# A change to a kernel

A Trainium2 kernel in Tile for eight cores. Each change is traced through the code before it is run; then its result is given, and at the end why.

## The inputs

From the reference program:

~~~python
kernel_name = 'mk_macaron_d1_jaxref_r2_cab18e'
~~~

The reference program's inputs, by name, type and shape, before any split over the cores:

~~~text
L0_attn_inp: bfloat16 [4, 2048, 512]
L0_attn_W_in: bfloat16 [512, 2048]
L0_attn_conv_w: bfloat16 [4, 1, 1024]
L0_attn_conv_b: bfloat16 [1024]
L0_attn_W_x: bfloat16 [1024, 32]
L0_attn_W_dt: bfloat16 [1024, 1024]
L0_attn_b_dt: bfloat16 [1024]
L0_attn_W_out: bfloat16 [1024, 512]
L0_attn_A: bfloat16 [1024, 16]
L0_attn_D: bfloat16 [1024]
L0_ffn_W_r: bfloat16 [512, 512]
L0_ffn_W_k: bfloat16 [512, 512]
L0_ffn_W_v: bfloat16 [512, 512]
L0_ffn_mu_r: bfloat16 [512]
L0_ffn_mu_k: bfloat16 [512]
~~~

## The kernel

This version passes the check below. Lines that stand in the diff are not repeated here, as marked.

~~~python
import numpy as np
import concourse.bass as bass
import concourse.tile as tile
from concourse import mybir
from concourse.libnrt import PhysicalAddress
from concourse.kernels.custom_comms.operand import DstId, remote_transfer
F32 = mybir.dt.float32
BF16 = mybir.dt.bfloat16
ACT = mybir.ActivationFunctionType
ALU = mybir.AluOpType
DR = bass.MemoryType.DRAM
PS = bass.MemoryType.PSUM
T = 2048
FCH = [(0, 512), (512, 512), (1024, 512), (1536, 256), (1792, 256)]
MCH = [(0, 384), (384, 512), (896, 512), (1408, 384), (1792, 256)]
NF, NM = len(FCH), len(MCH)
def y_pieces(c):
    s, n = MCH[c]
    out = []
    for f, (fs, fn) in enumerate(FCH):
        h = fn // 2
        for r in range(2):
            a, b = max(s, fs + r * h), min(s + n, fs + r * h + h)
            if a < b:
                out.append((f, r, a - s, a - fs - r * h, b - a))
    return out
NS = 16
def input_shard_spec():
    return {
        "L0_attn_inp": (("core_a", "core_b"), None, None),
        "L0_attn_conv_w": (None, None, "hbm"),
        "L0_attn_conv_b": ("hbm",),
        "L0_attn_W_dt": (None, "hbm"),
        "L0_attn_b_dt": ("hbm",),
        "L0_attn_A": ("hbm", None),
        "L0_attn_D": ("hbm",),
    }
def kernel(tc, ins, outs):
    K(tc, ins, outs).run()
class K:
    def __init__(self, tc, ins, outs):
        self.tc, self.nc, self.ins, self.out = tc, tc.nc, ins, outs[0]
    def run(self):
        tc, nc = self.tc, self.nc
        from contextlib import ExitStack
        with ExitStack() as st:
            pool = lambda name, bufs, **k: st.enter_context(tc.tile_pool(name=name, bufs=bufs, **k))
# ... lines 48 to 59 stand in the diff
            self.y_d = [d.tile([2, 128, 4, n // 2], BF16, name=f"yd{f}") for f, (s, n) in enumerate(FCH)]
            self.h_d = [d.tile([128, 4], BF16, name=f"hd{c}") for c in range(NF)]
            self.o_d = [d.tile([8, 128, (n // 256) * 512], BF16, name=f"od{c}") for c, (s, n) in enumerate(FCH)]
            self.res_d = [d.tile([n // 2, 512], F32, name=f"res{f}") for f, (s, n) in enumerate(FCH)]
            self.ct_d = [d.tile([NS, n], BF16, name=f"ctd{c}") for c, (s, n) in enumerate(MCH)]
            shared = [t[:] for t in self.xh_d + self.u_d + self.y_d + self.h_d + self.o_d]
            nsem = NF + NM + NM + NF + NF
            with tc.collective(replica_groups=[list(range(8))], shared_outs=shared, sems=nsem) as cc:
                self.cc = cc
# ... lines 69 to 92 stand in the diff
            me = arm.pa.phys
            rank = arm.logical % 2
            tr = []
            for dst_rank in range(2):
                sds = make(rank, dst_rank)
                pa = PhysicalAddress.from_phys((me & ~1) | ((me & 1) ^ rank ^ dst_rank))
                for i, sd in enumerate(sds):
                    e = 8 // len(sds)
                    tr.append(remote_transfer(
                        dst_ids=[DstId(rid=pa.rid, pnc=pa.pnc)],
                        dma_engine_mask=((1 << e) - 1) << (8 * dst_rank + e * i),
                        remote_sem=(sem[dst_rank] if isinstance(sem, tuple) else sem).sem,
# ... lines 105 to 111 stand in the diff
        idf = c.tile([128, 128], F32, name="idf")
        nc.sync.dma_start(idf[:], nc.inline_tensor(ident_np, name="ident_f")[:])
        self.idb = c.tile([128, 128], BF16, name="idb")
        nc.vector.tensor_copy(self.idb[:], idf[:])
        rm = c.tile([128, 1], F32, name="rmask")
        rtab = nc.inline_tensor(np.repeat(np.arange(8) % 2, 128).astype(np.float32).reshape(8, 128, 1), name="rtab")
        nc.sync.dma_start(rm[:], rtab[bass.ds(self.pid, 1), :, :].rearrange("a p f -> (a p) f"))
# ... lines 119 to 124 stand in the diff
            if dt is BF16:
                return t
# ... lines 127 to 136 stand in the diff
            else:
                w1 = c.tile([128, 4, 512], BF16, name=f"w{nm}1")
                w2 = c.tile([128, 4, 512], BF16, name=f"w{nm}2")
# ... lines 140 to 146 stand in the diff
                    nc.vector.tensor_scalar(wt[:, k, :], ps[:], 0.25, None, ALU.mult)
                else:
# ... lines 149 to 154 stand in the diff
        Win = ins["L0_attn_W_in"]
        self.wx_in = mat(c.tile([128, 4, 512], BF16, name="winx"), Win[:, bass.ds(r * 512, 512)].rearrange("(k p) m -> p k m", p=128))
        self.wz_in = mat(c.tile([128, 4, 512], BF16, name="winz"), Win[:, bass.ds(r * 512 + 1024, 512)].rearrange("(k p) m -> p k m", p=128))
        self.wdt = mat(c.tile([128, 8, 512], BF16, name="wdt"), ins["L0_attn_W_dt"][:, :].rearrange("(k p) m -> p k m", p=128))
        self.wxp = mat(c.tile([128, 8, 32], BF16, name="wxp"), ins["L0_attn_W_x"][:, :].rearrange("(k p) m -> p k m", p=128))
        self.wout = mat(c.tile([128, 8, 512], BF16, name="wout"), ins["L0_attn_W_out"][:, :].rearrange("(k p) m -> p k m", p=128))
        ab = mat(c.tile([128, 4, NS], BF16, name="Ab"), ins["L0_attn_A"][:, :].rearrange("(k p) s -> p k s", p=128))
        self.A = c.tile([128, 4, NS], F32, name="Af")
        nc.vector.tensor_copy(self.A[:], ab[:])
        self.bdt = vec("L0_attn_b_dt", 4)
        self.cb = vec("L0_attn_conv_b", 4)
        Df = vec("L0_attn_D", 4)
        cwb = c.tile([128, 4, 4], BF16, name="cwb")
        for j in range(4):
            nc.sync.dma_start(cwb[:, j, :], ins["L0_attn_conv_w"][j, 0, :].rearrange("(k p) -> p k", p=128))
        cw = c.tile([128, 4, 4], F32, name="cw")
        nc.vector.tensor_copy(cw[:], cwb[:])
        self.cdiag = c.tile([128, 4, 4, 128], BF16, name="cdiag")
        self.ddiag = c.tile([128, 4, 128], BF16, name="ddiag")
        for ct in range(4):
            for j in range(4):
                nc.vector.tensor_scalar(self.cdiag[:, ct, j, :], self.idb[:], cw[:, j, ct:ct + 1], None, ALU.mult)
            nc.vector.tensor_scalar(self.ddiag[:, ct, :], self.idb[:], Df[:, ct:ct + 1], None, ALU.mult)
# ... lines 178 to 396 stand in the diff
        z4 = self.zero4
# ... lines 398 to 444 stand in the diff
~~~

## The check

Each version is built for the chip and then run in the instruction-level simulator with its race detector on. The run must end, and the outputs must be finite and agree with the reference within bounds. A version can fail by a data race, a semaphore race, a deadlock, NaN or inf, wrong values, a read of memory that it has not written, or a refusal by the build. The simulator fills memory that was never written with NaN and refuses most reads of bytes that still belong to an earlier tile. Tile gives a tile its slot at its first write; tiles of one tag take their slots in the order in which the code first writes them, while other ready work may be reordered; a deadlock over slots is found when the kernel is built.

## Change 1, to the kernel above

~~~diff
--- before.py
+++ after.py
@@ -48,12 +48,11 @@
             self.cst = pool("cst", 1)
             self.w = pool("work", 2)
             self.dram = pool("dram", 1, space=DR)
-            self.pmm = pool("pmm", 3, space=PS)
+            self.pm = {"A": pool("pmA", 2, space=PS), "B": pool("pmB", 2, space=PS)}
             self.pb = pool("pb", 3, space=PS)
-            self.py = pool("py", 2, space=PS)
+            self.py = pool("py", 1, space=PS)
             self.pid = nc.sync.partition_id()
             self.r = self.pid % 2
-            self.consts()
             d = self.dram
             self.xh_d = [d.tile([128, 4, FCH[f][1]], BF16, name=f"xh{f}") for f in range(NF)]
             self.u_d = [d.tile([2, 128, 4 * n], BF16, name=f"ud{c}") for c, (s, n) in enumerate(MCH)]
@@ -69,24 +68,48 @@
                 sems = list(cc.sems)
                 take = lambda k: [sems.pop(0) for _ in range(k)]
                 self.s_x, self.s_u, self.s_y, self.s_h, self.s_o = take(NF), take(NM), take(NM), take(NF), take(NF)
-                self.body()
+                with tc.manual_schedule(engines={mybir.EngineType.Activation}):
+                    self.body()
     def body(self):
+        self.q = {"A": [], "B": []}
+        self.wait = {"A": 0, "B": 0}
+        self.st = {}
+        self.consts_f()
+        g = self.F1(0, "B")
+        for _ in g:
+            pass
+        self.consts_m()
         self.halo_send0()
-        self.F1(0)
-        self.F1(1)
-        self.M(0)
-        done = 0
+        self.q["A"] = [self.M(0, "A")]
+        self.q["B"] = [self.F1(1, "B")]
+        while self.q["A"] or self.q["B"]:
+            self.pump()
+        A = [[1], [2], [3], [4], []]
+        B = [[("F1", 2)], [("F1", 3), ("F1", 4)], [("F2", 0)], [("F2", 1)], [("F2", 2), ("F2", 3)]]
         for c in range(NM):
-            if c + 2 < NF:
-                self.F1(c + 2)
-            if c == NM - 3:
-                pass
-            if c + 1 < NM:
-                self.M(c + 1)
+            self.q["A"] = [self.M(m, "A") for m in A[c]]
+            self.q["B"] = [getattr(self, k)(f, "B") for k, f in B[c]]
+            self.wait = {"A": 0, "B": 0}
             self.scan(c)
-            while done < NF and sum(FCH[done]) <= sum(MCH[c]):
-                self.F2(done)
-                done += 1
+            left = 0
+            while self.q["A"] or self.q["B"]:
+                self.pump()
+                left += 1
+            print("slot", c, "left", left)
+        for _ in self.F2(NF - 1, "B"):
+            pass
+    def pump(self):
+        for k in "AB":
+            self.wait[k] -= 1
+            if self.wait[k] > 0:
+                continue
+            q = self.q[k]
+            while q:
+                try:
+                    self.wait[k] = next(q[0]) or 1
+                    break
+                except StopIteration:
+                    q.pop(0)
     def pair_send(self, sem, make):
         tc, cc = self.tc, self.cc
         for arm in tc.SwitchCoreId([mybir.EngineType.Pool], n=128):
@@ -105,7 +128,7 @@
                         src=sd[0], dst=sd[1]))
             if tr:
                 cc.remote_dma_fused(tr)
-    def consts(self):
+    def consts_f(self):
         nc, c, ins = self.nc, self.cst, self.ins
         r = self.r
         ident_np = np.eye(128, dtype=np.float32)
@@ -119,6 +142,7 @@
         self.rmask = rm
         self.mh = c.tile([128, 4], F32, name="mh")
         nc.vector.memset(self.mh[:], -0.5)
+        self.x0 = self.f1_load(0)
         def vec(name, k, dt=F32):
             t = c.tile([128, k], BF16, name=name + "_b")
             nc.sync.dma_start(t[:], ins[name][:].rearrange("(k p) -> p k", p=128))
@@ -127,10 +151,11 @@
             t2 = c.tile([128, k], F32, name=name + "_f")
             nc.vector.tensor_copy(t2[:], t[:])
             return t2
+        self.vec = vec
         mu = {"r": vec("L0_ffn_mu_r", 4), "k": vec("L0_ffn_mu_k", 4)}
         self.fw = {}
         for nm in ("r", "k", "v"):
-            wn = self.w.tile([128, 4, 512], BF16, tag="u", name="wnat")
+            wn = self.w.tile([128, 4, 512], BF16, tag="ua", name="wnat", bufs=1)
             nc.sync.dma_start(wn[:], ins["L0_ffn_W_" + nm][:, :].rearrange("(a p) c -> p a c", p=128))
             if nm == "v":
                 wt = c.tile([128, 4, 512], BF16, name="wvT")
@@ -140,7 +165,7 @@
                 om = c.tile([128, 4], F32, name=f"om{nm}")
                 nc.vector.tensor_scalar(om[:], mu[nm][:], -1.0, 1.0, ALU.mult, ALU.add)
             for k in range(4):
-                ps = self.pmm.tile([128, 512], BF16, tag="mm", name="psT")
+                ps = self.pm["AB"[k % 2]].tile([128, 512], BF16, tag="mm", name="psT")
                 for a in range(4):
                     nc.tensor.transpose(ps[:, a * 128:(a + 1) * 128], wn[:, a, k * 128:(k + 1) * 128], self.idb[:])
                 if nm == "v":
@@ -149,6 +174,23 @@
                     nc.vector.tensor_scalar(w1[:, k, :], ps[:], mu[nm][:, k:k + 1], None, ALU.mult)
                     nc.scalar.activation(w2[:, k, :], ps[:], ACT.Identity, scale=om[:, k:k + 1])
             self.fw[nm] = wt if nm == "v" else (w1, w2)
+        H = 8
+        hx = self.w.tile([H, 512], BF16, tag="lno", name="hx")
+        nc.vector.memset(hx[:], 0.0)
+        inp = ins["L0_attn_inp"]
+        for f, (fs, fn) in enumerate(FCH):
+            h = fn // 2
+            row = r * (h - 1) if f == 0 else r * h + (fs - 1)
+            nc.sync.dma_start(hx[f:f + 1, :], inp[0, bass.ds(row, 1), :])
+        hxn = self.ln_apply(hx[:], self.ln_stats(hx[:], H), H)
+        ps = self.pm["A"].tile([128, 512], BF16, tag="mm", name="psT")
+        for k in range(4):
+            nc.tensor.transpose(ps[:, k * H:(k + 1) * H], hxn[0:H, k * 128:(k + 1) * 128], self.idb[0:H, 0:H])
+        self.f1halo = c.tile([128, 4, H], BF16, name="f1halo")
+        nc.vector.tensor_copy(self.f1halo[:].rearrange("p k f -> p (k f)"), ps[:, 0:4 * H])
+        nc.vector.tensor_scalar(self.f1halo[:, :, 0], self.f1halo[:, :, 0], self.rmask[:], None, ALU.mult)
+    def consts_m(self):
+        nc, c, ins, r, vec = self.nc, self.cst, self.ins, self.r, self.vec
         def mat(t, src):
             nc.sync.dma_start(t[:], src)
             return t
@@ -178,219 +220,240 @@
         self.carry = c.tile([128, 4, NS], F32, name="carry")
         nc.vector.memset(self.carry[:], 0.0)
         self.xhalo = c.tile([128, 4, 4], BF16, name="xhalo")
-        H = 8
-        hx = self.w.tile([H, 512], BF16, tag="lno", name="hx", bufs=3)
-        nc.vector.memset(hx[:], 0.0)
-        inp = ins["L0_attn_inp"]
-        for f, (fs, fn) in enumerate(FCH):
-            h = fn // 2
-            row = r * (h - 1) if f == 0 else r * h + (fs - 1)
-            nc.sync.dma_start(hx[f:f + 1, :], inp[0, bass.ds(row, 1), :])
-        hxn = self.ln(hx[:], H, "hx")
-        ps = self.pmm.tile([128, 512], BF16, tag="mm", name="psT")
-        for k in range(4):
-            nc.tensor.transpose(ps[:, k * H:(k + 1) * H], hxn[0:H, k * 128:(k + 1) * 128], self.idb[0:H, 0:H])
-        self.f1halo = c.tile([128, 4, H], BF16, name="f1halo")
-        nc.vector.tensor_copy(self.f1halo[:].rearrange("p k f -> p (k f)"), ps[:, 0:4 * H])
-        nc.vector.tensor_scalar(self.f1halo[:, :, 0], self.f1halo[:, :, 0], self.rmask[:], None, ALU.mult)
         self.zero4 = c.tile([128, 4], BF16, name="zero4")
         nc.vector.memset(self.zero4[:], 0.0)
-    def ln(self, x, p, tag):
+    def ln_stats(self, x, p=128):
         nc, w = self.nc, self.w
         bs = w.tile([128, 6], F32, tag="bs", name="bs")
         nc.vector.bn_stats(bs[0:p, :], x)
         mv = w.tile([128, 2], F32, tag="mv", name="mv")
         nc.vector.bn_aggr(mv[0:p, :], bs[0:p, :])
-        ve = w.tile([128, 2], F32, tag="ve", name="ve")
-        nc.gpsimd.tensor_scalar(ve[0:p, 0:1], mv[0:p, 1:2], 1e-5, 1.0, ALU.add, ALU.mult)
-        rs = w.tile([128, 2], F32, tag="rs", name="rs")
-        nc.gpsimd.tensor_tensor(rs[0:p, 0:1], ve[0:p, 0:1], self.mh[0:p, 0:1], ALU.pow)
-        nm = w.tile([128, 2], F32, tag="nm", name="nm")
-        nc.vector.scalar_tensor_tensor(nm[0:p, 0:1], mv[0:p, 0:1], -1.0, rs[0:p, 0:1], ALU.mult, ALU.mult)
-        o = w.tile([128, 512], BF16, tag="lno", name="lno", bufs=3)
-        nc.scalar.activation(o[0:p, :], x, ACT.Identity, bias=nm[0:p, 0:1], scale=rs[0:p, 0:1])
+        rs = w.tile([128, 2], F32, tag="rs", name="rs", bufs=4)
+        nc.gpsimd.tensor_scalar(rs[0:p, 0:1], mv[0:p, 1:2], 1e-5, -0.5, ALU.add, ALU.pow)
+        nc.gpsimd.tensor_scalar(rs[0:p, 1:2], mv[0:p, 0:1], rs[0:p, 0:1], -1.0, ALU.mult, ALU.mult)
+        return rs
+    def ln_apply(self, x, rs, p=128):
+        o = self.w.tile([128, 512], BF16, tag="lno", name="lno", bufs=2)
+        self.nc.scalar.activation(o[0:p, :], x, ACT.Identity, bias=rs[0:p, 1:2], scale=rs[0:p, 0:1])
         return o
-    def transpose_to(self, dst3, src, nk=4):
+    def mm(self, Q, dt=F32):
+        return self.pm[Q].tile([128, 512], dt, tag="mm", name="mm" + Q)
+    def transpose_to(self, Q, dst3, src):
         nc = self.nc
-        ps = self.pmm.tile([128, 512], BF16, tag="mm", name="psT")
+        ps = self.mm(Q, BF16)
         for k in range(4):
             nc.tensor.transpose(ps[:, k * 128:(k + 1) * 128], src[:, k * 128:(k + 1) * 128], self.idb[:])
         nc.scalar.activation(dst3, ps[:].rearrange("p (k t) -> p k t", k=4), ACT.Copy)
-    def ffn(self, xT, h):
+    def norm_T(self, Q, xs, dst):
+        rs = [self.ln_stats(x) for x in xs]
+        yield 6
+        for i, x in enumerate(xs):
+            o = self.ln_apply(x, rs[i])
+            yield 1
+            self.transpose_to(Q, dst(i), o)
+            yield 1
+    def ffn(self, Q, xT, h, fin):
         nc, w = self.nc, self.w
         nt = h // 128
         wr1, wr2 = self.fw["r"]
         wk1, wk2 = self.fw["k"]
         ths = []
         for i in range(nt):
-            ps = self.pmm.tile([128, 512], F32, tag="mm", name="psr")
+            ps = self.mm(Q)
             for k in range(4):
                 nc.tensor.matmul(ps[:], xT[:, k, 1 + 128 * i:129 + 128 * i], wr1[:, k, :], start=(k == 0), stop=False)
                 nc.tensor.matmul(ps[:], xT[:, k, 128 * i:128 + 128 * i], wr2[:, k, :], start=False, stop=(k == 3))
-            th = w.tile([128, 512], BF16, tag="th", name="th", bufs=3)
+            th = w.tile([128, 512], BF16, tag="th", name="th", bufs=2)
             nc.scalar.activation(th[:], ps[:], ACT.Tanh, scale=0.5)
             ths.append(th)
+            yield 1
         ka = w.tile([128, 4, 256], BF16, tag="ka", name="ka", bufs=1)
         for m in range(4):
-            ps = self.pmm.tile([128, 512], F32, tag="mm", name="psk")
+            ps = self.mm(Q)
             for k in range(4):
                 nc.tensor.matmul(ps[:, 0:h], wk1[:, k, m * 128:(m + 1) * 128], xT[:, k, 1:1 + h], start=(k == 0), stop=False)
                 nc.tensor.matmul(ps[:, 0:h], wk2[:, k, m * 128:(m + 1) * 128], xT[:, k, 0:h], start=False, stop=(k == 3))
-            kr = w.tile([128, 256], F32, tag="kr", name="kr")
+            kr = w.tile([128, 256], F32, tag="kr", name="kr", bufs=1)
             nc.scalar.activation(kr[:, 0:h], ps[:, 0:h], ACT.Relu)
             nc.scalar.activation(ka[:, m, 0:h], kr[:, 0:h], ACT.Square)
+            yield 1
         for i in range(nt):
-            ps = self.pmm.tile([128, 512], F32, tag="mm", name="psv")
+            ps = self.mm(Q)
             for m in range(4):
                 nc.tensor.matmul(ps[:], ka[:, m, 128 * i:128 * i + 128], self.fw["v"][:, m, :], start=(m == 0), stop=(m == 3))
-            yield i, ths[i], ps
-    def F1(self, f):
-        nc, w = self.nc, self.w
+            fin(i, ths[i], ps)
+            yield 1
+    def f1_load(self, f):
         fs, fn = FCH[f]
         h = fn // 2
+        x = self.w.tile([128, 2, 512], BF16, tag="f1x", name="f1x", bufs=1)
+        inp = self.ins["L0_attn_inp"]
+        self.nc.sync.dma_start(x[:, 0:h // 128, :], inp[0, bass.ds(self.r * h + fs, h), :].rearrange("(i p) d -> p i d", p=128))
+        return x
+    def F1(self, f, Q):
+        nc, w = self.nc, self.w
+        h = FCH[f][1] // 2
         nt = h // 128
-        x = w.tile([128, 2, 512], BF16, tag="f1x", name="f1x", bufs=1)
-        inp = self.ins["L0_attn_inp"]
-        nc.sync.dma_start(x[:, 0:nt, :], inp[0, bass.ds(self.r * h + fs, h), :].rearrange("(i p) d -> p i d", p=128))
-        xT = w.tile([128, 4, 257], BF16, tag="xT", name="xT")
+        if f == 0:
+            x = self.x0
+        else:
+            x = self.f1_load(f)
+            yield 3
+        xT = w.tile([128, 4, 257], BF16, tag="xT", name="xT", bufs=1)
         nc.vector.tensor_copy(xT[:, :, 0], self.f1halo[:, :, f])
+        yield from self.norm_T(Q, [x[:, i, :] for i in range(nt)], lambda i: xT[:, :, 1 + 128 * i:129 + 128 * i])
+        x1s = [w.tile([128, 512], F32, tag="x3", name="x1", bufs=2) for i in range(nt)]
+        def fin(i, th, ps):
+            nc.vector.scalar_tensor_tensor(x1s[i][:], th[:], 1.0, ps[:], ALU.add, ALU.mult)
+            nc.gpsimd.tensor_tensor(x1s[i][:], x1s[i][:], x[:, i, :], ALU.add)
+        yield from self.ffn(Q, xT, h, fin)
+        yield 3
+        x2T = w.tile([128, 4, h], BF16, tag=f"x2T{h}", name="x2T", bufs=1)
+        rs = [self.ln_stats(x[:]) for x in x1s]
+        yield 6
         for i in range(nt):
-            o = self.ln(x[:, i, :], 128, "f1")
-            self.transpose_to(xT[:, :, 1 + 128 * i:129 + 128 * i], o)
-        x2T = w.tile([128, 4, h], BF16, tag=f"x2T{h}", name="x2T", bufs=1)
-        for i, th, ps in self.ffn(xT, h):
-            x1 = w.tile([128, 512], F32, tag="x1", name="x1")
-            nc.vector.scalar_tensor_tensor(x1[:], th[:], 1.0, ps[:], ALU.add, ALU.mult)
-            nc.gpsimd.tensor_tensor(x1[:], x1[:], x[:, i, :], ALU.add)
-            o = self.ln(x1[:], 128, "f1b")
-            res = w.tile([128, 512], F32, tag="res", name="res", bufs=1)
-            nc.gpsimd.tensor_tensor(res[:], x1[:], o[:], ALU.add)
-            nc.sync.dma_start(self.res_d[f][128 * i:128 * i + 128, :], res[:])
-            self.transpose_to(x2T[:, :, 128 * i:128 * i + 128], o)
+            o = self.ln_apply(x1s[i][:], rs[i])
+            yield 1
+            self.transpose_to(Q, x2T[:, :, 128 * i:128 * i + 128], o)
+            nc.gpsimd.tensor_tensor(x1s[i][:], x1s[i][:], o[:], ALU.add)
+            nc.sync.dma_start(self.res_d[f][128 * i:128 * i + 128, :], x1s[i][:])
+            yield 1
         xh = self.xh_d[f]
         self.pair_send(self.s_x[f], lambda rank, dr: [(x2T[:], xh[:, :, rank * h:rank * h + h])])
         self.cc.wait_inc(self.s_x[f], 16, acquire=[xh[:]])
+        yield 1
     def load_xh(self, dst, lo, hi):
         for f, (fs, fn) in enumerate(FCH):
             a, b = max(lo, fs), min(hi, fs + fn)
             if a < b:
                 self.nc.sync.dma_start(dst[:, :, a - lo:b - lo], self.xh_d[f][:, :, a - fs:b - fs])
-    def M(self, c):
+    def M(self, c, Q):
         nc, w = self.nc, self.w
         s, n = MCH[c]
-        first, last = c == 0, c == len(MCH) - 1
+        nb = n // 128
+        first, last = c == 0, c == NM - 1
         lo, hi = (0 if first else s + 2), min(T, s + n + 2)
         nn = hi - lo
+        off = lo - s
         xm = w.tile([128, 4, 516], BF16, tag="xm", name="xm", bufs=1)
         self.load_xh(xm, s, hi)
-        off = lo - s
-        u = w.tile([128, 4, n], BF16, tag="u", name="u")
-        z = [w.tile([128, 512], BF16, tag="z", name="z", bufs=6) for _ in range(4)]
-        for ct in range(4):
-            xs = w.tile([128, 516], BF16, tag="xs", name="xs")
+        yield 4
+        base = 1 if first else 3
+        xss = []
+        for ct in range(4):
+            xs = w.tile([128, 516], BF16, tag="xs", name="xs", bufs=4)
             if first:
-                nc.gpsimd.memset(xs[:, 0:1], 0.0)
-                base = 1
+                nc.vector.memset(xs[:, 0:1], 0.0)
             else:
-                nc.gpsimd.tensor_copy(xs[:, 0:3], self.xhalo[:, ct, 0:3])
-                base = 3
-            done = 0
-            while done < nn:
-                m = min(512, nn - done)
-                ps = self.pmm.tile([128, 512], F32, tag="mm", name="psx")
-                for k in range(4):
-                    nc.tensor.matmul(ps[:, 0:m], self.wx_in[:, k, ct * 128:(ct + 1) * 128], xm[:, k, off + done:off + done + m], start=(k == 0), stop=(k == 3))
-                nc.scalar.activation(xs[:, base + done:base + done + m], ps[:, 0:m], ACT.Copy)
-                done += m
+                nc.vector.tensor_copy(xs[:, 0:3], self.xhalo[:, ct, 0:3])
+            ps = self.mm(Q)
+            for k in range(4):
+                nc.tensor.matmul(ps[:, 0:nn], self.wx_in[:, k, ct * 128:(ct + 1) * 128], xm[:, k, off:off + nn], start=(k == 0), stop=(k == 3))
+            nc.scalar.activation(xs[:, base:base + nn], ps[:, 0:nn], ACT.Copy)
             if last:
-                nc.gpsimd.memset(xs[:, base + nn:base + nn + 2], 0.0)
+                nc.vector.memset(xs[:, base + nn:base + nn + 2], 0.0)
             else:
-                nc.gpsimd.tensor_copy(self.xhalo[:, ct, 0:3], xs[:, n:n + 3])
-            ps = self.pmm.tile([128, 512], F32, tag="mm", name="psc")
-            for j in range(4):
-                nc.tensor.matmul(ps[:, 0:n], self.cdiag[:, ct, j, :], xs[:, j:j + n], start=(j == 0), stop=(j == 3))
-            nc.scalar.activation(u[:, ct, 0:n], ps[:, 0:n], ACT.Silu, bias=self.cb[:, ct:ct + 1])
-        for ct in range(4):
-            ps = self.pmm.tile([128, 512], F32, tag="mm", name="psz")
+                nc.vector.tensor_copy(self.xhalo[:, ct, 0:3], xs[:, n:n + 3])
+            xss.append(xs)
+            yield 1
+        z = w.tile([128, 4, 512], BF16, tag="z", name="z")
+        for ct in range(4):
+            ps = self.mm(Q)
             for k in range(4):
                 nc.tensor.matmul(ps[:, 0:n], self.wz_in[:, k, ct * 128:(ct + 1) * 128], xm[:, k, 0:n], start=(k == 0), stop=(k == 3))
-            nc.scalar.activation(z[ct][:, 0:n], ps[:, 0:n], ACT.Silu)
+            nc.scalar.activation(z[:, ct, 0:n], ps[:, 0:n], ACT.Copy)
+            yield 1
+        u = w.tile([128, 4, n], BF16, tag="u", name="u")
+        for ct in range(4):
+            ps = self.mm(Q)
+            for j in range(4):
+                nc.tensor.matmul(ps[:, 0:n], self.cdiag[:, ct, j, :], xss[ct][:, j:j + n], start=(j == 0), stop=(j == 3))
+            nc.scalar.activation(u[:, ct, 0:n], ps[:, 0:n], ACT.Silu, bias=self.cb[:, ct:ct + 1])
+        nc.scalar.activation(z[:, :, 0:n], z[:, :, 0:n], ACT.Silu)
         ud = self.u_d[c]
         self.pair_send(self.s_u[c], lambda rank, dr: [(u[:].rearrange("p k t -> p (k t)"), ud[rank])])
         self.cc.wait_inc(self.s_u[c], 16, acquire=[ud[:]])
         ua = w.tile([128, 8, 512], BF16, tag="ua", name="ua", bufs=1)
         for rr in range(2):
             nc.sync.dma_start(ua[:, rr * 4:rr * 4 + 4, 0:n], ud[rr].rearrange("p (k t) -> p k t", k=4))
-        delta = [w.tile([128, 512], F32, tag="delta", name="delta", bufs=6) for _ in range(4)]
-        nb = n // 128
-        vT = [w.tile([128, 512], BF16, tag="vT", name="vT", bufs=6) for _ in range(nb)]
-        for ct in range(4):
-            ps = self.pmm.tile([128, 512], F32, tag="mm", name="psd")
+        yield 9
+        ps = self.mm(Q)
+        for k in range(8):
+            nc.tensor.matmul(ps[0:2 * NS, 0:n], self.wxp[:, k, :], ua[:, k, 0:n], start=(k == 0), stop=(k == 7))
+        bc = w.tile([2 * NS, 512], BF16, tag="bc", name="bc", bufs=1)
+        nc.scalar.activation(bc[:, 0:n], ps[0:2 * NS, 0:n], ACT.Copy)
+        nc.sync.dma_start(self.ct_d[c][:], bc[NS:2 * NS, 0:n])
+        yield 2
+        ps = self.mm(Q, BF16)
+        for tb in range(nb):
+            nc.tensor.transpose(ps[:, tb * NS:(tb + 1) * NS], bc[0:NS, tb * 128:(tb + 1) * 128], self.idb[0:NS, 0:NS])
+        bt = w.tile([128, 4, NS], F32, tag="bt", name="bt")
+        nc.scalar.activation(bt[:, 0:nb, :], ps[:, 0:nb * NS].rearrange("p (b s) -> p b s", s=NS), ACT.Copy)
+        yield 1
+        delta = w.tile([128, 4, 512], BF16, tag="delta", name="delta")
+        dB = []
+        for ct in range(4):
+            ps = self.mm(Q)
             for k in range(8):
                 nc.tensor.matmul(ps[:, 0:n], self.wdt[:, k, ct * 128:(ct + 1) * 128], ua[:, k, 0:n], start=(k == 0), stop=(k == 7))
-            nc.scalar.activation(delta[ct][:, 0:n], ps[:, 0:n], ACT.Softplus, bias=self.bdt[:, ct:ct + 1])
-            v = w.tile([128, 512], BF16, tag="v", name="v")
-            nc.gpsimd.tensor_tensor(v[:, 0:n], delta[ct][:, 0:n], u[:, ct, 0:n], ALU.mult)
-            ps = self.pmm.tile([128, 512], BF16, tag="mm", name="psvt")
+            nc.scalar.activation(delta[:, ct, 0:n], ps[:, 0:n], ACT.Identity, bias=self.bdt[:, ct:ct + 1])
+            if ct < nb:
+                db = w.tile([128, NS, 128], BF16, tag="dB", name="dB", bufs=8)
+                nc.gpsimd.affine_select(out=db[:], in_=bt[:, ct, :].unsqueeze(2).to_broadcast([128, NS, 128]), pattern=[[0, NS], [1, 128]],
+                                        base=0, channel_multiplier=-1, compare_op=ALU.is_equal, fill=0.0)
+                dB.append(db)
+            yield 2
+        nc.scalar.activation(delta[:, :, 0:n], delta[:, :, 0:n], ACT.Softplus)
+        yield 1
+        vT = []
+        for ct in range(4):
+            v = w.tile([128, 512], BF16, tag="v", name="v", bufs=1)
+            nc.vector.tensor_tensor(v[:, 0:n], delta[:, ct, 0:n], u[:, ct, 0:n], ALU.mult)
+            ps = self.mm(Q, BF16)
             for tb in range(nb):
                 nc.tensor.transpose(ps[:, tb * 128:(tb + 1) * 128], v[:, tb * 128:(tb + 1) * 128], self.idb[:])
-            for tb in range(nb):
-                nc.vector.tensor_copy(vT[tb][:, ct * 128:(ct + 1) * 128], ps[:, tb * 128:(tb + 1) * 128])
-        dB = []
-        for tb in range(nb):
-            ps = self.pmm.tile([128, 512], F32, tag="mm", name="psB")
-            for k in range(8):
-                nc.tensor.matmul(ps[:, 0:NS], ua[:, k, tb * 128:(tb + 1) * 128], self.wxp[:, k, 0:NS], start=(k == 0), stop=(k == 7))
-            bt = w.tile([128, NS], F32, tag="bt", name="bt")
-            nc.scalar.activation(bt[:], ps[:, 0:NS], ACT.Copy)
-            db = w.tile([128, NS, 128], BF16, tag="dB", name="dB", bufs=5)
-            nc.gpsimd.affine_select(out=db[:], in_=bt[:].unsqueeze(2).to_broadcast([128, NS, 128]), pattern=[[0, NS], [1, 128]],
-                                    base=0, channel_multiplier=-1, compare_op=ALU.is_equal, fill=0.0)
-            dB.append(db)
-        ps = self.pmm.tile([128, 512], F32, tag="mm", name="psC")
-        for k in range(8):
-            nc.tensor.matmul(ps[0:NS, 0:n], self.wxp[:, k, NS:2 * NS], ua[:, k, 0:n], start=(k == 0), stop=(k == 7))
-        cT = w.tile([NS, 512], BF16, tag="cT", name="cT", bufs=1)
-        nc.scalar.activation(cT[:, 0:n], ps[0:NS, 0:n], ACT.Copy)
-        nc.sync.dma_start(self.ct_d[c][:], cT[:, 0:n])
+            vt = w.tile([128, 512], BF16, tag="vT", name="vT", bufs=6)
+            nc.scalar.activation(vt[:, 0:n], ps[:, 0:n], ACT.Copy)
+            vT.append(vt)
+            yield 1
         Cb = []
         for g in range(4):
-            cb = w.tile([128, 4, 512], BF16, tag="Cb", name="Cb", bufs=5)
+            cb = w.tile([128, 4, 512], BF16, tag="Cb", name="Cb", bufs=6)
             nc.sync.dma_start(cb[:, :, 0:n], self.ct_d[c][4 * g:4 * g + 4, :].unsqueeze(0).to_broadcast([128, 4, n]))
             Cb.append(cb)
-        self.st = getattr(self, "st", {})
         self.st[c] = (u, z, delta, vT, dB, Cb)
+        yield 1
     def scan(self, c):
         nc, w = self.nc, self.w
         s, n = MCH[c]
         nb = n // 128
         u, z, delta, vT, dB, Cb = self.st.pop(c)
-        pcs = y_pieces(c)
-        ygs = [w.tile([128, 4, ln], BF16, tag=f"yg{j}_{ln}", name="yg", bufs=1) for j, (f, rk, a, o, ln) in enumerate(pcs)]
         for ct in range(4):
             yps = self.py.tile([128, 512], F32, tag="y", name="yps")
-            nc.tensor.matmul(yps[:, 0:n], self.ddiag[:, ct, :], u[:, ct, 0:n], start=True, stop=False)
             for g in range(4):
-                h4 = w.tile([128, 4, 512], BF16, tag="h4", name="h4", bufs=2)
+                h4 = w.tile([128, 4, 512], BF16, tag="h4", name="h4", bufs=3)
                 for q in range(4):
                     si = 4 * g + q
-                    a = w.tile([128, 512], F32, tag="a", name="a", bufs=4)
-                    nc.scalar.activation(a[:, 0:n], delta[ct][:, 0:n], ACT.Exp, scale=self.A[:, ct, si:si + 1])
+                    a = w.tile([128, 512], F32, tag="a", name="a", bufs=5)
+                    nc.scalar.activation(a[:, 0:n], delta[:, ct, 0:n], ACT.Exp, scale=self.A[:, ct, si:si + 1])
                     b = self.pb.tile([128, 512], F32, tag="b", name="b")
                     for tb in range(nb):
-                        nc.tensor.matmul(b[:, tb * 128:(tb + 1) * 128], vT[tb][:, ct * 128:(ct + 1) * 128], dB[tb][:, si, :], start=True, stop=True)
+                        nc.tensor.matmul(b[:, tb * 128:(tb + 1) * 128], vT[ct][:, tb * 128:(tb + 1) * 128], dB[tb][:, si, :], start=True, stop=True)
                     init = 0.0 if c == 0 else self.carry[:, ct, si:si + 1]
                     nc.vector.tensor_tensor_scan(h4[:, q, 0:n], a[:, 0:n], b[:, 0:n], init, ALU.mult, ALU.add)
-                if c < len(MCH) - 1:
+                    if q < 3:
+                        self.pump()
+                if c < NM - 1:
                     nc.gpsimd.tensor_copy(self.carry[:, ct, 4 * g:4 * g + 4], h4[:, :, n - 1])
-                hc = w.tile([128, 4, 512], BF16, tag="hc", name="hc", bufs=2)
-                nc.gpsimd.tensor_tensor(hc[:, :, 0:n], h4[:, :, 0:n], Cb[g][:, :, 0:n], ALU.mult)
+                nc.gpsimd.tensor_tensor(h4[:, :, 0:n], h4[:, :, 0:n], Cb[g][:, :, 0:n], ALU.mult)
                 for q in range(4):
-                    nc.tensor.matmul(yps[:, 0:n], self.idb[:], hc[:, q, 0:n], start=False, stop=(g == 3 and q == 3))
-            for yg, (f, rk, a0, o, ln) in zip(ygs, pcs):
-                nc.vector.tensor_tensor(yg[:, ct, :], yps[:, a0:a0 + ln], z[ct][:, a0:a0 + ln], ALU.mult)
+                    nc.tensor.matmul(yps[:, 0:n], self.idb[:], h4[:, q, 0:n], start=(g == 0 and q == 0), stop=False)
+                self.pump()
+            nc.tensor.matmul(yps[:, 0:n], self.ddiag[:, ct, :], u[:, ct, 0:n], start=False, stop=True)
+            nc.vector.tensor_tensor(z[:, ct, 0:n], yps[:, 0:n], z[:, ct, 0:n], ALU.mult)
+        pcs = y_pieces(c)
         def mk(rank, dr):
-            return [(yg[:], self.y_d[f][rank, :, :, o:o + ln]) for yg, (f, rk, a0, o, ln) in zip(ygs, pcs) if rk == dr]
+            return [(z[:, ct, a0:a0 + ln], self.y_d[f][rank, :, ct, o:o + ln]) for (f, rk, a0, o, ln) in pcs if rk == dr for ct in range(4)]
         self.pair_send(self.s_y[c], mk)
         self.cc.wait_inc(self.s_y[c], 16, acquire=[self.y_d[f][:] for f in sorted({p[0] for p in pcs})])
     def halo_send0(self):
@@ -398,47 +461,50 @@
         def mk(rank, dr):
             return [(z4[:], self.h_d[0][:])] if rank == dr == 0 else []
         self.pair_send((self.s_h[0], None), mk)
-    def F2(self, f):
+    def F2(self, f, Q):
         nc, w = self.nc, self.w
         s, n = FCH[f]
-        c = f
         h = n // 2
         nt = h // 128
         ym = w.tile([128, 8, 256], BF16, tag="ym", name="ym", bufs=1)
         for rr in range(2):
             nc.sync.dma_start(ym[:, rr * 4:rr * 4 + 4, 0:h], self.y_d[f][rr])
-        xT = w.tile([128, 4, 257], BF16, tag="xT", name="xT")
-        x3s = []
+        x3s = [w.tile([128, 512], F32, tag="x3", name="x3", bufs=2) for i in range(nt)]
         for i in range(nt):
-            ps = self.pmm.tile([128, 512], F32, tag="mm", name="pso")
+            nc.sync.dma_start(x3s[i][:], self.res_d[f][128 * i:128 * i + 128, :])
+        yield 6
+        xT = w.tile([128, 4, 257], BF16, tag="xT", name="xT", bufs=1)
+        for i in range(nt):
+            ps = self.mm(Q)
             for k in range(8):
                 nc.tensor.matmul(ps[:], ym[:, k, 128 * i:128 * i + 128], self.wout[:, k, :], start=(k == 0), stop=(k == 7))
-            x3 = w.tile([128, 512], F32, tag="x3", name="x3", bufs=2)
-            nc.sync.dma_start(x3[:], self.res_d[f][128 * i:128 * i + 128, :])
-            nc.vector.tensor_tensor(x3[:], x3[:], ps[:], ALU.add)
-            o = self.ln(x3[:], 128, "f2")
-            self.transpose_to(xT[:, :, 1 + 128 * i:129 + 128 * i], o)
-            x3s.append(x3)
+            nc.vector.tensor_tensor(x3s[i][:], x3s[i][:], ps[:], ALU.add)
+            yield 1
+        yield from self.norm_T(Q, [x[:] for x in x3s], lambda i: xT[:, :, 1 + 128 * i:129 + 128 * i])
         hl = w.tile([128, 4], BF16, tag="hl", name="hl")
         nc.vector.tensor_copy(hl[:], xT[:, :, h])
         def mk(rank, dr):
             if rank == dr or (rank == 1 and f == NF - 1):
                 return []
-            return [(hl[:], self.h_d[c if rank == 0 else c + 1][:])]
-        self.pair_send((self.s_h[c + 1] if c + 1 < NF else None, self.s_h[c]), mk)
-        self.cc.wait_inc(self.s_h[c], 8, acquire=[self.h_d[c][:]])
+            return [(hl[:], self.h_d[f if rank == 0 else f + 1][:])]
+        self.pair_send((self.s_h[f + 1] if f + 1 < NF else None, self.s_h[f]), mk)
+        self.cc.wait_inc(self.s_h[f], 8, acquire=[self.h_d[f][:]])
         hin = w.tile([128, 4], BF16, tag="hin", name="hin")
-        nc.sync.dma_start(hin[:], self.h_d[c][:])
+        nc.sync.dma_start(hin[:], self.h_d[f][:])
+        yield 7
         nc.vector.tensor_copy(xT[:, :, 0], hin[:])
+        yield 1
         ob = w.tile([128, 2, 512], BF16, tag="ob", name="ob", bufs=1)
-        for i, th, ps in self.ffn(xT, h):
-            t = w.tile([128, 512], F32, tag="x1", name="x1")
+        def fin(i, th, ps):
+            t = w.tile([128, 512], F32, tag="x1", name="x1", bufs=1)
             nc.vector.scalar_tensor_tensor(t[:], th[:], 1.0, ps[:], ALU.add, ALU.mult)
             nc.gpsimd.tensor_tensor(ob[:, i, :], t[:], x3s[i][:], ALU.add)
-        od = self.o_d[c]
-        inc = self.cc.remote_dma_broadcast_einops(od[:], ob[:, 0:nt, :].rearrange("p i d -> p (i d)"), remote_sem=self.s_o[c], repeat="R p f -> S R p f")
-        self.cc.wait_inc(self.s_o[c], inc, acquire=[od[:]])
+        yield from self.ffn(Q, xT, h, fin)
+        od = self.o_d[f]
+        inc = self.cc.remote_dma_broadcast_einops(od[:], ob[:, 0:nt, :].rearrange("p i d -> p (i d)"), remote_sem=self.s_o[f], repeat="R p f -> S R p f")
+        self.cc.wait_inc(self.s_o[f], inc, acquire=[od[:]])
         for b in range(4):
             for rr in range(2):
                 nc.sync.dma_start(self.out[b, s + rr * h:s + rr * h + h, :].rearrange("(i p) d -> p i d", p=128),
                                   od[2 * b + rr].rearrange("p (i d) -> p i d", d=512))
+        yield 1
~~~

### Trace

1. Hunks in order.
   - Pools: `pmm` 3 becomes `pmA` 2 and `pmB` 2; `pb` stays 3; `py` goes from 2 to 1.
   - `body`: runs under `manual_schedule` for Activation; generators M (queue A) and F1/F2 (queue B) are advanced by `pump`.
   - `consts` is split; `wnat` moves to tag `ua`; the halo block moves into `consts_f`; F1's first load becomes `x0`.
   - `ln` is split; `rs` holds both scale and bias, the power by `tensor_scalar`.
   - `ffn` and F1: x1 moves to tag `x3`; the residual is added in place.
   - M: one `z` tile and one bf16 `delta` tile; a joint B/C projection `bc`; `vT` per ct; dB 8, Cb 6, xs 4 slots.
   - `scan`: h4 is multiplied in place; ddiag goes last; `z` is multiplied in place and sent per ct.
   - F2: a generator, with x3 loaded early.

2. PSUM: 2 + 2 + 3 + 1 = 8 one-bank tiles, the full 8 banks of 2 KiB. The largest fp32 tile is 512 columns, one bank. Fits exactly.

3. SBUF per partition, main terms. Added: dB +12 KiB, Cb +4, h4 +4, xs +2, z +2, a +2. Removed: hc 8, the yg tags 7, delta 4, xT 2, x1 2, res 2, and about 1 each for lno, th, kr and v. The net is roughly 3 KiB less, so space does not grow.

4. Is anything used before `consts_m` creates it? F1(0) uses `idb`, `fw`, `f1halo` and `x0`, all made in `consts_f`. `zero4` exists before `halo_send0`, and `wout` before any F2. `self.vec` is stored before it is read. Names resolve.

5. Does M read xh before F1 sends it? M(0) has hi = 386, all in chunk 0, which is drained first. M(1) has hi = 898 and needs F1(1), finished before scan 0. M(2) has hi = 1410 and needs F1(2), listed in slot 0. M(3) has hi = 1794 and needs F1(3) and F1(4), slot 1. M(4) has hi = 2048 from s = 1792 and needs F1(4), slot 1. F2(0) needs tokens below 512: scans 0 and 1, run in slot 2. F2(1) needs scan 2, slot 3. F2(2) and F2(3) need scan 3, slot 4. F2(4) follows scan 4. Every producer is earlier in the code.

6. Fixed Activation order against slots: can an Activation write need a slot that only later Activation work frees? Each scan has 4·16 = 64 pumps. M(c+1) runs at pump 1 (load), 5–8 (xs), 9–12 (z), 13 (u), 22 (bc), 24 (bt), 25/27/29/31 (delta), 33 (softplus), 34–37 (vT), 38 (Cb).
   - vT has 6 slots. Four belong to scan c, so the third write of M(c+1), at pump 36, needs scan c's vT[0]. Pump 36 lies in ct = 2 (33–48); all Exp work of ct = 0 was issued by pump 16. The fourth, at 37, needs vT[1], whose Exp work ended by pump 32. Closed.
   - z, u and delta have 2 slots; the older owner is chunk c−1, whose scan and send precede.
   - xs has 4 slots, all released by M's own conv matmuls of the previous chunk.

7. Cb at pump 38: 6 slots, so its third tile needs scan c's Cb[0], still used at ct = 3, g = 0. It is a Sync DMA, not an Activation write. Could a blocked DMA hold F1's load, on which Activation then waits before ct = 3? Only Activation is fixed; other ready work may be reordered, and F1's load carries another tag. Scan c itself needs no later Sync DMA. It closes under the stated scheduling rule.

8. B-queue tags: after `consts_f`, `x3`, `xT`, `lno`, `rs`, `th`, `ka` are used only by generators in queue B, which run one after another. F1 holds at most 2 x3, freed by the residual DMA; F2 takes 2. `rs` holds 2 of 4. The initial hx and hxn take both lno slots; hx is freed by the activation in `ln_apply` that reads it, hxn by the halo transposes. Each queue has its own `mm` pool, and each `mm` tile is read before the next-but-one is written. No cross-queue cycle.

9. Scan body by values. `a` has 5 slots, freed by Vector scans that need b (PE) and h4. h4 is freed by PE matmuls into the single y bank; that is freed by Vector's multiply into z, which needs no later Exp. For g = 0, q = 0 start is true; ddiag ends with stop. The carry copy reads column n−1 before the in-place multiply, and Tile tracks this write-after-read and the write to `carry`. The Trainium skill warns that Pool cores are not a barrier between each other, but both ops stay on their own partitions.

10. Indices in M. For c = 0: nn = 386, base 1, xs filled to 387, conv reads up to 3 + 384 = 387. For c = 1: lo = 386, nn = 512, filled to 515, conv reads 515. For the last: nn = 254, 3 + 254 + 2 = 259 = 3 + 256. nn never passes 512, so dropping the loop is exact. dB is built for ct < nb, and nb ≤ 4.

11. `bc`: wxp has 32 columns, rows 0–15 B and 16–31 C. The transpose [16,128] gives [128,16] at even, word-aligned columns. The Trainium skill says transposes of 2-byte elements write pairs as whole words, and these runs of 16 satisfy it. vT[ct] block tb is [time, channel], matching `dB[tb]`. Values agree; `bt` was rounded into bf16 dB already.

12. Send counts: does `e = 8 // len(sds)` reach 0 or miss the wait of 16? Pieces per destination rank: c = 0 gives 1 and 1; c = 1 gives 1 and 2 (384–512, 768–896 for rank 1); c = 2 gives 1 and 2; c = 3 gives 1 and 2; c = 4 gives 1 and 1. With four ct each, lists are 4 or 8 long, e is 2 or 1, and 4·2 = 8·1 = 8 engines. Two sources give 16, as `wait_inc(self.s_y[c], 16` expects, if each engine adds one. The lines of the fused call in `pair_send` are not altered.

13. Operands: GpSimd's compute touches only SBUF, such as `rs`, `x1s`, `h4`, `db`. Add then pow in one `tensor_scalar`, then a pointer scalar rs[:,0:1]: the earlier code had add/mult `tensor_scalar` and pow as `tensor_tensor`. The Trainium skill does not say pow is barred there. Vector ops have at most one PSUM input. The bias is −mean·rstd as before.

14. Precision: delta is now bf16 before and after Softplus, feeding Exp. The relative error is that of two bf16 roundings, comparable to the bf16 v, dB and h4 already there.

15. Cross-core waits: F2(f) on rank 1 waits for rank 0's hl in the same F2; rank 0 waits for rank 1's F2(f−1). Both sends precede any dependent Activation work, so no ring forms.

16. Weighing: the riskiest new access is the third vT write by Activation in fixed order; the pump count 36 against 16 closes it. Remaining doubt lies in the many-piece fused send, the pow form and the Sync ordering around Cb. The forecast is a pass.

Verdict before the run: it passes the check (chance of passing: 73 in 100).

### Result

The version was refused by the build.

~~~text
AssertionError: tensor_scalar on nc.gpsimd: op0=add and op1=pow must each be one of bypass, add, subtract, mult, max, min, is_equal, is_gt, is_ge, is_le, is_lt, the Pool engine's TENSOR_SCALAR op set (neuron-cc: NCC_IXCG966 "Instruction engine check failed (Pool)"; a bit-vector op pair is a Vector-engine-only form there, NCC_IBIR766). not_equal and the bit-vector ops run on nc.vector.tensor_scalar; divide, pow, mod and abs_max on neither engine's tensor_scalar
~~~

## Trying a fix

The message names a `tensor_scalar` on `nc.gpsimd` with op0=add and op1=pow. It lists the operators that Pool's form admits and says that pow runs on neither engine's `tensor_scalar`. The only printed line with that pair is in `ln_stats`, which the change wrote to fuse the old `ve` step with the power: `nc.gpsimd.tensor_scalar(rs[0:p, 0:1], mv[0:p, 1:2], 1e-5, -0.5, ALU.add, ALU.pow)`. Step 13 noticed the new form but let it pass. The repair must give (variance + 1e-5)^-0.5 by admitted forms. The first kernel did so with add/mult and then a `tensor_tensor` pow against `self.mh`, which `consts_f` still fills with -0.5. Moving the line to Vector would be refused too. Column 1 of `rs` can hold the sum until the bias overwrites it. That next line uses mult twice, which is admitted.

~~~diff
--- before.py
+++ after.py
@@ -230,5 +230,6 @@
         nc.vector.bn_aggr(mv[0:p, :], bs[0:p, :])
         rs = w.tile([128, 2], F32, tag="rs", name="rs", bufs=4)
-        nc.gpsimd.tensor_scalar(rs[0:p, 0:1], mv[0:p, 1:2], 1e-5, -0.5, ALU.add, ALU.pow)
+        nc.gpsimd.tensor_scalar(rs[0:p, 1:2], mv[0:p, 1:2], 1e-5, 1.0, ALU.add, ALU.mult)
+        nc.gpsimd.tensor_tensor(rs[0:p, 0:1], rs[0:p, 1:2], self.mh[0:p, 0:1], ALU.pow)
         nc.gpsimd.tensor_scalar(rs[0:p, 1:2], mv[0:p, 0:1], rs[0:p, 0:1], -1.0, ALU.mult, ALU.mult)
         return rs
~~~

Both instructions have forms that the first kernel built and passed with. No tile or slot is added: column 1 is written, read by the power, then overwritten by the bias, on the same partitions and under tracked dependencies. `mh` is set before the first `ln_stats`. The refusal came early, so faults in the fixed Activation order, the space total or the sends of 4 or 8 pieces may still be hidden. Those outweigh any risk in the patch. Chance of passing: 62 in 100.

The patched version passed the check.

The run confirms that the refused `add`/`pow` pair was the only fault this check found. The patched version was not run on a chip. The patch cures the fault, with the same epsilon, power and bias. It gives up only the folding of sum and power into one instruction; the shared `rs` tile stays, as does the rest of the change. The printed code shows no other place to mend.

## Why change 1 failed

An operator is admitted per engine and instruction form together, not per engine alone. That rule comes from the build's message, which gives the Pool set for `tensor_scalar` and says that pow runs on neither engine's `tensor_scalar`. Before the change, `ln` kept within it: its `tensor_scalar` used only add and mult, and pow stood in a `tensor_tensor` whose second operand was the constant tile `mh`.

On a chip. The build refuses this version, so no program exists and nothing reaches a chip.

The trace in hindsight. Step 13 went wrong. It saw the new pair, "Add then pow in one `tensor_scalar`", and closed with "The Trainium skill does not say pow is barred there". The step took that as permission, though no printed line of the first kernel used pow in a `tensor_scalar`. The printed code held a hint, not the rule: the removed lines spent a `tensor_scalar` with a dummy `1.0, ALU.add, ALU.mult` and a separate `tensor_tensor` against a constant tile, a detour that suggests the scalar form was unavailable. `mh` was also still being set in the failing version, with no printed reader left.

The scheduling, slot and send-count arguments did not decide the case. The patched version leaves those lines as they were, and it built and passed, so the count of 16 in step 12 held and the Sync loads of step 7 brought no deadlock in the check.

Step 16 listed the pow form among its remaining doubts, but ranked the `vT` write as the riskiest access and forecast a pass, which was false.

To carry over. When a change folds two instructions into one, check each op against the set that the chosen engine admits for that instruction form: on GpSimd pow passed here as a `tensor_tensor` op and was refused as a `tensor_scalar` op. A constant tile left without a reader can point to the instruction form that was abandoned.
